# A change to a kernel

A Trainium2 kernel in raw Bass. Each change is traced through the code before it is run; then its result is given, and at the end why.

## The inputs

From the reference program:

~~~python
kernel_name = 'mk_adaln_attn_ffn_d1_seqx_r2_8c72aa'
~~~

The reference program's inputs, by name, type and shape:

~~~text
x: float32 [2, 2048, 512]
cond_1024: float32 [2, 512]
L0_cond_conv_b: float32 [512]
L0_cond_Wp: float32 [512, 128]
L0_cond_bp: float32 [128]
L0_cond_Ws: float32 [512, 64]
L0_cond_bs: float32 [64]
L0_cond_A_log: float32 [64]
L0_cond_dt_log: float32 [64]
L0_cond_Wo: float32 [64, 512]
L0_cond_bo: float32 [512]
L0_attn_ln_g: float32 [512]
L0_attn_ln_b: float32 [512]
L0_attn_W_in: float32 [512, 2048]
L0_attn_conv_w: float32 [1024, 1, 4]
L0_attn_conv_b: float32 [1024]
L0_attn_W_b: float32 [1024, 16]
L0_attn_W_c: float32 [1024, 16]
L0_attn_W_delta: float32 [1024, 1024]
L0_attn_b_delta: float32 [1024]
L0_attn_log_A: float32 [1024, 16]
L0_attn_Dp: float32 [1024]
L0_attn_W_out: float32 [1024, 512]
L0_cond2_base_layer: float32 [512, 512]
L0_cond2_w1: float32 [512, 512]
L0_cond2_b1: float32 [512]
L0_cond2_w2: float32 [512, 8192]
L0_cond2_b2: float32 [8192]
L0_cond2_ln_g: float32 [512]
L0_cond2_ln_b: float32 [512]
L0_ffn_w1: float32 [2048, 512]
L0_ffn_b1: float32 [2048]
L0_ffn_w2: float32 [512, 2048]
L0_ffn_b2: float32 [512]
~~~

## The kernel

This version passes the check below. Parts that the changes do not touch are left out, as marked.

~~~python
from contextlib import ExitStack
import concourse.bass as bass
from concourse import mybir
ALU = mybir.AluOpType
ACT = mybir.ActivationFunctionType
F32 = mybir.dt.float32
BF16 = mybir.dt.bfloat16
AX = mybir.AxisListType
P = 128
B, L, D = 2, 2048, 512
T = 256
NBLK = B * L // T
# ... lines 13 to 16 left out
ND = DI // P
NS = 16
G = 4
NG = NS // G
NQ = ND * NG
RING = 4
NPC = 2
GP = G // NPC
NCOL = NG + ND - 1
FIRST = (28, 9)
F = 2048
KF = F // P
RANK = 8
NY = N0 + 2
EPS = 1e-5
MAGIC = 12582912.0
CAP = 2.0 ** 40
V_TAP, V_CONVB, V_BP, V_BS, V_ALOG, V_DTLOG = 0, 8, 12, 13, 14, 15
V_LNG, V_LNB, V_CW, V_CB, V_BD, V_DP, V_LOGA = 16, 20, 24, 56, 64, 72, 80
# ... lines 36 to 42 stand in the diff
def jobs_of(k, bank):
    return [j for j in BANK if BANK[j] == bank and (k >= 1 or j not in BACK) and (0 <= k < NBLK or j not in TURN)
            and (k < NBLK - 1 or j in BACK + TURN)]
def jobs_before(job, k):
    bank = BANK[job]
    if isinstance(k, int):
        return sum(len(jobs_of(i, bank)) for i in range(-1, k)) + jobs_of(k, bank).index(job)
    mine = jobs_of(1, bank)
    first = len(jobs_of(-1, bank)) + len(jobs_of(0, bank))
    return len(mine) * k + (first - len(mine) + mine.index(job))
def wait(eng, sem, value):
    if isinstance(value, int) and value <= 0:
        return
    eng.wait_ge(sem, value)
def scan_phase(nc, V, big, s_big, vec, xT_in, w_p, w_s, w_o, w_in, w_bc, w_delta, w_out, f_w1, f_w2, c2_w1, c2_w2,
               lr_dram, x2_dram):
    ctx = ExitStack()
    with ctx:
# ... lines 61 to 77 left out
        half = sb("half", [P, NT + G])
# ... lines 79 to 90 left out
        ln_full = sb("lnbuf", [P, 2 * 2 * T])
        lnbuf = ln_full[:, :].rearrange("p (s t) -> p s t", s=2)
# ... lines 93 to 97 left out
        xb = sb("xb", [P, 2, ND, T])
        delta = sb("delta", [P, 2, ND, T])
# ... lines 100 to 102 left out
        ring = sb("ring", [P, RING, G, T])
# ... lines 104 to 113 left out
        chunk = [v.rearrange("p (k c) -> p k c", k=KD) for v in (
            delta[:, 0, :, :].rearrange("p a b -> p (a b)"), zs[:, 0, :, :].rearrange("p a b -> p (a b)"),
            xb[:, 0, :, :].rearrange("p a b -> p (a b)"))]
        wfree = Wtap[:, :, :, :].rearrange("p a b c -> p (a b c)")
        ct = wfree[:, 0:6 * KD].rearrange("p (i d b) -> p i d b", i=3, b=2)
        cs = wfree[:, 32:36].rearrange("p (i b) -> p i b", i=2)
        hT = wfree[:, 40:40 + 2 * KD].rearrange("p (d b) -> p d b", b=2)
        ones = wfree[:, 128:128 + P]
        xw = ln_full[0:2, 0:2 * D].rearrange("p (s c) -> p s c", s=2)
        Woc = gbuf[0:N0 + 1, :, :, :].rearrange("p a b c -> p (a b c)")
        WoTg = xdp[:, :, :].rearrange("p a b -> p (a b)")[:, 0:KD * NY].rearrange("p (d n) -> p d n", d=KD)
        MTk = ring[:, 1:RING, :, :].rearrange("p a b c -> p (a b c)")[:, 0:ND * 4 * NY]\
            .rearrange("p (m k n) -> p m k n", m=ND, k=4)
        cond = V[:, V_COND:V_COND + 2 * KD].rearrange("p (d b) -> p d b", b=2)
        NCH = 2 * RANK
        a_ps = [pb(f"a_ps{i}", [P, G, T]) for i in range(2)]
        work = [pb(f"work{i}", [P, 512]) for i in range(2)]
# ... lines 131 to 137 stand in the diff
        s_ident = sem("s_ident")
        s_zero = sem("s_zero")
        s_setA = sem("s_setA")
        s_setD = sem("s_setD")
        s_biasmm = sem("s_biasmm")
        full = [sem(f"bank_full{i}") for i in range(2)]
        free = [sem(f"bank_free{i}") for i in range(2)]
        s_e0 = sem("s_e0")
        s_tanh = sem("s_tanh")
        s_l0 = sem("s_l0")
        s_c0 = sem("s_c0")
        s_sc0 = sem("s_sc0")
        s_y0k = sem("s_y0k")
        s_stat = sem("s_stat")
        s_rstd = sem("s_rstd")
        s_yh = sem("s_yh")
# ... lines 154 to 161 left out
        s_mxc = sem("s_mxc")
# ... lines 163 to 170 left out
        s_aclr = sem("s_aclr")
        s_bl = [sem(f"s_bl{g}") for g in range(NG)]
        s_cl = [sem(f"s_cl{g}") for g in range(NG)]
        s_dexp = sem("s_dexp")
        s_dmin = sem("s_dmin")
        s_dln = sem("s_dln")
        s_delta = sem("s_delta")
        s_u = sem("s_u")
        s_bx = sem("s_bx")
# ... lines 180 to 207 left out
        def delta_ready(eng, k, dt):
            eng.wait_ge(s_delta, 2 * k + dt // (ND // 2) + 1)
# ... lines 210 to 213 left out
        def _(sp):
# ... lines 215 to 224 left out
            def step(k, par, front, back, scan):
                n = k + 1
                last = isinstance(k, int) and k == NBLK - 1
                if front and not (isinstance(k, int) and k == NBLK - 2):
                    sp.wait_ge(full[BANK["PRJ"]], jobs_before("PRJ", k) + 1)
                    sp.dma_start(xT[:, :, :], xT_in[bass.ds(n + 1, 1)].rearrange("a p k t -> (a p) k t"))\
                        .then_inc(s_xload, 16)
                if last:
                    sp.wait_ge(s_scan, NQ * k)
# ... lines 234 to 236 left out
                if back:
                    for tt in range(NT):
                        sp.wait_ge(free[BANK[f"WOUT{tt}"]], jobs_before(f"WOUT{tt}", k) + 1)
                        sp.dma_start(x2_dram[bass.ds(k - 1, 1), tt].rearrange("a p d -> (a p) d"),
                                     x2row[:, :]).then_inc(s_st[tt], 16)
                if last:
                    sp.wait_ge(full[BANK["WOUT1"]], jobs_before("WOUT1", k) + 1)
# ... lines 244 to 248 left out
                    for c in range(1, NCH):
                        if c == 1:
                            sp.wait_ge(full[BANK["WOUT1"]], jobs_before("WOUT1", k) + 1)
# ... lines 252 to 263 left out
                if front:
                    bpar = 1 - par
                    sp.wait_ge(free[BANK["BC"]], jobs_before("BC", k) + 1)
# ... lines 267 to 270 left out
                    sp.dma_start(B0[:, bpar, :], b0_dram[bpar:bpar + 1, :].to_broadcast([P, NS])).then_inc(s_b0l, 16)
                    def bload(g):
                        if scan:
                            sp.wait_ge(s_bx, NQ * n - NG + g + 1)
                        sp.dma_start(Bbc[:, G * g:G * g + G, :],
                                     bc_dram[bpar:bpar + 1, G * g:G * g + G, :].to_broadcast([P, G, T]))\
                            .then_inc(s_bl[g], 16)
                    def cload(g):
                        if scan:
                            sp.wait_ge(s_hc, NPC * (NQ * n - NG + g + 1))
                        sp.dma_start(Cbc[:, G * g:G * g + G, :],
                                     bc_dram[bpar:bpar + 1, NS + G * g:NS + G * g + G, :].to_broadcast([P, G, T]))\
# ... lines 283 to 296 left out
        def _(pool):
            nc.gpsimd.memset(ident[:, :], 1.0).then_inc(s_zero, 1)
            nc.gpsimd.memset(half[:, 0:NT], -0.5).then_inc(s_zero, 1)
            nc.gpsimd.memset(half[:, NT:NT + G], 1.0).then_inc(s_zero, 1)
# ... lines 301 to 313 left out
            ident1 = half[:, NT:NT + G].rearrange("p (g o) -> p g o", o=1)
# ... lines 315 to 317 left out
            def first_col(half, n, bp):
                if half == 0:
                    pool.wait_ge(s_b0l, 16 * n + 16)
                pool.wait_ge(s_delta, 2 * n + half + 1)
# ... lines 322 to 324 left out
                d0 = delta[:, bp, lo:hi, 0:1]
                nc.gpsimd.tensor_tensor(a0[:, :, :], d0.to_broadcast([P, ND // 2, NS]), nA[:, lo:hi, :], ALU.mult)\
                    .then_inc(s_a0, 1)
                nc.gpsimd.tensor_tensor(u0[:, :].rearrange("p (d o) -> p d o", o=1), d0, xb[:, bp, lo:hi, 0:1], ALU.mult)\
# ... lines 329 to 331 left out
                nc.gpsimd.tensor_tensor(first[:, lo:hi, :], u0[:, :].rearrange("p (d o) -> p d o", o=1)
                                        .to_broadcast([P, ND // 2, NS]),
                                        B0[:, bp, :].rearrange("p (d s) -> p d s", d=1).to_broadcast([P, ND // 2, NS]),
                                        ALU.mult).then_inc(s_a0, 1)
            def first_sum(half, n, bp):
                lo, hi = ND // 2 * half, ND // 2 * half + ND // 2
                pool.wait_ge(s_a0e, 2 * n + half + 1)
                nc.gpsimd.tensor_tensor(a0[:, :, :], a0[:, :, :], carry[:, bp, lo:hi, :], ALU.mult).then_inc(s_a0, 1)
                pool.wait_ge(s_a0, 4 * (2 * n + half) + 4)
                nc.gpsimd.tensor_tensor(first[:, lo:hi, :], first[:, lo:hi, :], a0[:, :, :], ALU.add)\
                    .then_inc(s_first, 1)
            def step(k, par, front, back, scan):
                for q in range(NQ):
# ... lines 345 to 347 left out
                    if scan and q == FIRST[1]:
                        first_col(1, k, par)
                    if scan and q == FIRST[1] + 2:
                        first_sum(1, k, par)
                    if front and q == FIRST[0]:
                        first_col(0, k + 1, 1 - par)
                    if front and q == FIRST[0] + 2:
                        first_sum(0, k + 1, 1 - par)
                    if isinstance(k, int) and k == NBLK - 1:
                        if q == 0:
                            pool.wait_ge(full[BANK["PRJ"]], jobs_before("PRJ", k - 1) + 1)
# ... lines 359 to 367 left out
                    if g == 0:
                        wait(pool, s_xb, 2 * k + (2 if dt >= ND // 2 else 1))
                        wait(pool, s_tr, NQ * k + NG * (dt - 2) + 1)
                        nc.gpsimd.tensor_tensor(xdp[:, dt % 2, :], xb[:, par, dt, :],
                                                V[:, V_DP + dt:V_DP + dt + 1].to_broadcast([P, T]), ALU.mult)\
                            .then_inc(s_xdp, 1)
                    pool.wait_ge(s_scan, NQ * k + q + 1)
                    h = ring[:, q % RING, :, :]
                    nc.gpsimd.tensor_tensor(carry[:, par, dt, G * g:G * g + G].rearrange("p (g o) -> p g o", o=1),
                                            h[:, :, T - 1:T], ident1, ALU.mult).then_inc(s_carry, 1)
                    if dt == 0:
                        pool.wait_ge(s_cl[g], 16 * k + 16)
                    pool.wait_ge(s_carry, NQ * k + q + 1)
                    for c in range(NPC):
                        hp = ring[:, q % RING, GP * c:GP * c + GP, :]
                        nc.gpsimd.tensor_tensor(hp, hp, Cbc[:, G * g + GP * c:G * g + GP * c + GP, :], ALU.mult)\
# ... lines 384 to 386 left out
        def _(act):
            act.wait_ge(s_vec, 16)
            nc.scalar.activation(sc0[0:N0, 0:2], V[0:N0, V_ALOG:V_ALOG + 2], ACT.Exp).then_inc(s_setA, 1)
            act.wait_ge(s_setD, 1)
            nc.scalar.activation(sc0[0:N0, 0:2], sc0[0:N0, 0:2], ACT.Ln, bias=1.0).then_inc(s_setA, 1)
            nc.scalar.activation(nA[:, :, :].rearrange("p a b -> p (a b)"), V[:, V_LOGA:V_LOGA + ND * NS], ACT.Exp)\
                .then_inc(s_setA, 1)
            def step(k, par, front, back, scan):
                n, fp = k + 1, 1 - par
                def take(job, step_of=k):
                    act.wait_ge(full[BANK[job]], jobs_before(job, step_of) + 1)
                    return work[BANK[job]]
                def prj():
                    ps = take("PRJ")
                    if isinstance(k, int) and k == -1:
                        act.wait_ge(s_setD, 8)
                    nc.scalar.activation(e0[:, :], ps[0:N0, 0:T], ACT.Exp, bias=sc0[0:N0, 4:5]).then_inc(s_e0, 1)
                    wait(act, s_c0, 6 * n)
                    nc.scalar.activation(c0[:, :], ps[N0:P, 0:T], ACT.Tanh, bias=sc0[N0:P, 4:5]).then_inc(s_tanh, 1)
                def prj_ln():
                    act.wait_ge(s_c0, 6 * n + 1)
                    nc.scalar.activation(e0[:, :], e0[:, :], ACT.Ln, bias=1.0).then_inc(s_l0, 1)
                def wout(tt):
# ... lines 410 to 415 left out
                    nc.scalar.activation(x2row[:, :], ps[:, :], ACT.Copy).then_inc(free[BANK[job]], 1)
                def y0scale():
                    ps = take("YT")
                    act.wait_ge(s_rstd, n + 1)
                    for tt in range(NT):
                        r = nc.scalar.activation(y0r[:, tt, 0:N0 + 1], ps[:, NY * tt:NY * tt + N0 + 1], ACT.Copy,
                                                 scale=nrm[:, 1, tt:tt + 1])
                    r.then_inc(free[BANK["YT"]], 1)
                def y0back():
                    ps = take("YB")
                    nc.scalar.activation(y0s[0:NY, fp, 0:3], y0s[0:NY, fp, T:T + 3], ACT.Copy).then_inc(s_yh, 1)
                    act.wait_ge(s_yh, n + 1)
                    nc.scalar.activation(y0s[0:NY, fp, 3:T + 3], ps[0:NY, 0:T], ACT.Copy).then_inc(free[BANK["YB"]], 1)
# ... lines 429 to 433 left out
                def mx_copy():
                    for m in range(ND):
                        act.wait_ge(s_mxp, m + 1)
                        nc.scalar.activation(Mx[0:NY, :, P * m:P * m + P],
                                             abank[2 + m % 2][0:NY, :].rearrange("p (k c) -> p k c", k=4), ACT.Copy)\
                            .then_inc(s_mxc, 1)
                def zcopy(j):
                    ps = take(f"Z{j}")
                    if j == 0:
                        wait(act, s_gate, ND * k)
                    nc.scalar.activation(zs[:, fp, j // 2, 512 * (j % 2):512 * (j % 2) + 512], ps[:, :], ACT.Copy)\
                        .then_inc(free[BANK[f"Z{j}"]], 1)
                def xcopy(j):
                    ps = take(f"XB{j}")
                    for m in range(2):
                        mt = 2 * j + m
                        r = nc.scalar.activation(xb[:, fp, mt, :], ps[:, T * m:T * m + T], ACT.Identity,
                                                 bias=V[:, V_CB + mt:V_CB + mt + 1])
                    r.then_inc(free[BANK[f"XB{j}"]], 1)
                def silu():
                    for j in (ND // 2 - 2, ND // 2 - 1):
                        act.wait_ge(free[BANK[f"XB{j}"]], jobs_before(f"XB{j}", k) + 1)
                    for i in range(2):
                        v = xb[:, fp, 4 * i:4 * i + 4, :].rearrange("p a b -> p (a b)")
                        nc.scalar.activation(v, v, ACT.Silu).then_inc(s_xb, 1)
                def zsilu():
                    for j in (2, 3):
                        act.wait_ge(free[BANK[f"Z{j}"]], jobs_before(f"Z{j}", k) + 1)
                    for tt in range(NT):
                        v = zs[:, fp, tt, :]
                        r = nc.scalar.activation(v, v, ACT.Silu)
                    r.then_inc(s_zs, 1)
                def bc():
                    ps = take("BC")
                    wait(act, s_bcw, 32 * n)
                    nc.scalar.activation(bcs[:, :], ps[0:2 * NS, 0:T], ACT.Copy).then_inc(free[BANK["BC"]], 1)
                def dexp(j, late):
                    ps = take(f"DL{j}", k - 1 if late else k)
                    b = k if late else n
                    if j >= 2:
                        act.wait_ge(s_delta, 2 * b + 1)
# ... lines 475 to 485 stand in the diff
                def first_exp(half, b):
                    act.wait_ge(s_a0, 4 * (2 * b + half) + 1)
                    v = a0[:, :, :].rearrange("p a b -> p (a b)")
                    nc.scalar.activation(v, v, ACT.Exp).then_inc(s_a0e, 1)
                def gT(pair, gp):
                    ps = take(f"GT{pair}")
                    nc.scalar.activation(xb[:, gp, 2 * pair:2 * pair + 2, :],
                                         ps[:, :].rearrange("p (m t) -> p m t", m=2), ACT.Copy)\
                        .then_inc(free[BANK[f"GT{pair}"]], 1)
                def gelu():
                    act.wait_ge(s_h, 1)
                    for m in range(KD):
                        r = nc.scalar.activation(hT[:, m, :], work[0][:, 8 + 2 * m:8 + 2 * m + 2], ACT.Gelu,
                                                 bias=V[:, V_C2B1 + m:V_C2B1 + m + 1])
                    r.then_inc(s_hT, 1)
                def rowcopy(c):
                    act.wait_ge(s_row, c + 1)
                    if c < 2:
                        act.wait_ge(s_delta, 2 * NBLK)
# ... lines 505 to 516 stand in the diff
                    dt, g = q // NG, q % NG
                    if scan and q == FIRST[1] + 3:
                        first_exp(1, k)
                    if front and q == FIRST[0] + 3:
                        first_exp(0, k + 1)
                    if isinstance(k, int) and k == -1 and q == 13:
                        mz_copy()
                        mx_copy()
                    for job in (back_plan.get(q, []) if back else []):
                        job()
                    for job in (next_plan.get(q, []) if front else []):
                        job()
                    for job in (scan_plan.get(q, []) if scan else []):
                        job()
                    if scan and q in turned:
                        gT(turned[q], par)
                    if isinstance(k, int) and k == NBLK - 1:
                        if q == 11:
                            gelu()
                        for c in range(NCH - LATE):
                            if q == min(row_slot(c) + 3, NQ):
                                rowcopy(c)
                    if isinstance(k, int) and k == NBLK and q in (3, 10):
                        rowcopy(NCH - LATE + (q > 3))
                    if q == NQ:
# ... lines 542 to 546 left out
                    if isinstance(k, int) and k == 0 and q == 0:
                        act.wait_ge(s_setD, 8)
                        act.wait_ge(s_aclr, 3)
                    wait(act, s_scan, NQ * k + q - 1)
                    for i in range(G):
                        s = G * g + i
                        r = nc.scalar.activation(a_ps[q % 2][:, i, 1:T], delta[:, par, dt, 1:T], ACT.Exp,
                                                 scale=nA[:, dt, s:s + 1])
# ... lines 555 to 557 left out
        def _(dve):
            dve.wait_ge(s_setA, 1)
            dve.tensor_scalar(sc0[0:N0, 0:2], sc0[0:N0, 0:2], CAP, None, ALU.min).then_inc(s_setD, 1)
# ... lines 561 to 564 left out
            dve.scalar_tensor_tensor(sc0[0:N0, 2:3], sc0[0:N0, 0:1], -1.0, sc0[0:N0, 1:2], ALU.mult, ALU.mult)\
                .then_inc(s_setD, 1)
            dve.wait_ge(s_setD, 3)
            dve.tensor_scalar(sc0[0:N0, 3:4], sc0[0:N0, 2:3], 1.0, None, ALU.add).then_inc(s_setD, 1)
            dve.wait_ge(s_ident, 1)
            dve.tensor_scalar(nA[:, :, :], nA[:, :, :], -1.0, None, ALU.mult).then_inc(s_setD, 1)
            dve.wait_ge(s_w[0], 16)
            for tap in range(2):
                for d in range(KD):
                    r = dve.tensor_scalar(Wtap[:, tap, d, :], Wp[:, d, :],
                                          V[:, V_TAP + 4 * tap + d:V_TAP + 4 * tap + d + 1], None, ALU.mult)
                r.then_inc(s_setD, 1)
            dve.wait_ge(s_w[2], 16)
            dve.tensor_reduce(mark[0:N0 + 1, :], Wo[0:N0 + 1, :], AX.X, ALU.add).then_inc(s_woc, 1)
            dve.wait_ge(s_woc, 1)
            dve.tensor_scalar(sc0[0:N0 + 1, 5:6], mark[0:N0 + 1, :], 1.0 / D, None, ALU.mult).then_inc(s_woc, 1)
# ... lines 581 to 584 left out
            for d in range(KD):
                r = dve.tensor_scalar(WoTg[:, d, 0:N0 + 1], abank[0][:, P * d:P * d + N0 + 1],
                                      V[:, V_LNG + d:V_LNG + d + 1], None, ALU.mult)
            r.then_inc(s_wog, 1)
            dve.wait_ge(s_biasmm, 1)
            dve.tensor_tensor(sc0[:, 4:5], work[0][:, 0:1], V[:, V_BP:V_BP + 1], ALU.add).then_inc(s_setD, 1)
            def step(k, par, front, back, scan):
                n, fp = k + 1, 1 - par
                def gates0():
                    dve.wait_ge(s_e0, n + 1)
                    dve.tensor_scalar(e0[:, :], e0[:, :], CAP, None, ALU.min).then_inc(s_c0, 1)
                def scan0():
# ... lines 597 to 599 left out
                    dve.scalar_tensor_tensor(e0[:, :], ps[0:N0, 0:T], sc0[0:N0, 4:5], e0[:, :],
                                             ALU.add, ALU.max).then_inc(s_c0, 1)
                    dve.wait_ge(s_c0, base + 2)
                    dve.wait_ge(s_tanh, n + 1)
                    dve.scalar_tensor_tensor(ps[0:N0, T:2 * T], ps[0:N0, T:2 * T], V[0:N0, V_BS:V_BS + 1], e0[:, :],
                                             ALU.add, ALU.mult).then_inc(s_c0, 1)
                    dve.wait_ge(s_c0, base + 3)
                    dve.tensor_tensor_scan(ps[0:N0, T:2 * T], sc0[0:N0, 3:4].to_broadcast([N0, T]), ps[0:N0, T:2 * T],
                                           carry0[:, fp:fp + 1], ALU.mult, ALU.add).then_inc(s_sc0, 1)
                    dve.wait_ge(s_sc0, n + 1)
                    dve.tensor_copy(carry0[:, fp:fp + 1], ps[0:N0, 2 * T - 1:2 * T]).then_inc(s_c0, 1)
                    dve.scalar_tensor_tensor(y0[0:N0, :], ps[0:N0, T:2 * T], sc0[0:N0, 1:2], c0[:, :],
                                             ALU.mult, ALU.mult).then_inc(s_c0, 1)
                    dve.wait_ge(s_c0, base + 5)
                    dve.memset(mark[:, :], 0.0).then_inc(free[BANK["PRJ"]], 1)
                def keep_y0():
                    if back:
                        dve.wait_ge(full[BANK["WOUT1"]], jobs_before("WOUT1", k) + 1)
                    dve.wait_ge(s_c0, 6 * n + 5)
                    dve.tensor_copy(y0k[:, fp, :], y0[:, :]).then_inc(s_c0, 1)
                def stats(tt):
                    job = f"WO{tt}"
                    dve.wait_ge(full[BANK[job]], jobs_before(job, k) + 1)
                    dve.bn_stats(stat[:, tt, :], work[BANK[job]][:, :]).then_inc(free[BANK[job]], 1)
                def stats_end():
                    dve.wait_ge(free[BANK["WO1"]], jobs_before("WO1", k) + 1)
                    dve.memset(mark[:, :], 0.0)
                    for tt in range(NT):
                        r = dve.bn_aggr(mv[:, tt, :], stat[:, tt, :])
                    r.then_inc(s_stat, 1)
                    dve.wait_ge(s_stat, 2 * n + 1)
                    dve.tensor_scalar(nrm[:, 0, :], mv[:, :, 1], EPS, None, ALU.add).then_inc(s_stat, 1)
                def mx_scale():
                    for m in range(ND):
                        if m % 4 == 0:
                            dve.wait_ge(s_mxt, m // 4 + 1)
                        ps = abank[m // 4][:, NY * (m % 4):NY * (m % 4) + NY]
                        for tap in range(4):
# ... lines 638 to 652 stand in the diff
                    if dt % 2 == 0 and (dt > 0 or back):
                        last = f"GT{(dt // 2 - 1) % (ND // 2)}"
                        dve.wait_ge(full[BANK[last]], jobs_before(last, k) + 1)
                    dve.tensor_tensor(gbuf[:, dt % 2, :, :], yT_ps[:, :, :], zs[:, gp, :, P * dt:P * dt + P],
                                      ALU.mult).then_inc(s_gate, 1)
                def cond_norm(part):
                    def over_d(v):
                        return v.rearrange("p (a b) -> p a b", a=1).to_broadcast([P, KD, 2])
                    if part == 0:
                        dve.wait_ge(s_csum, 1)
                        dve.tensor_scalar(cs[:, 0, :], work[0][:, 0:2], 1.0 / D, None, ALU.mult).then_inc(s_cln, 1)
                        dve.wait_ge(s_cln, 1)
                        dve.tensor_tensor(ct[:, 0, :, :], cond, over_d(cs[:, 0, :]), ALU.subtract).then_inc(s_cln, 1)
                        dve.wait_ge(s_cln, 2)
                        dve.tensor_tensor(ct[:, 1, :, :], ct[:, 0, :, :], ct[:, 0, :, :], ALU.mult)\
                            .then_inc(s_cln, 1)
                    elif part == 1:
                        dve.wait_ge(s_csum, 2)
                        dve.tensor_scalar(cs[:, 1, :], work[0][:, 2:4], 1.0 / D, EPS, ALU.mult, ALU.add)\
                            .then_inc(s_cln, 1)
                    else:
                        dve.wait_ge(s_cpow, 1)
                        dve.tensor_tensor(ct[:, 1, :, :], ct[:, 0, :, :], over_d(cs[:, 1, :]), ALU.mult)\
                            .then_inc(s_cln, 1)
                        dve.wait_ge(s_cln, 5)
                        for d in range(KD):
                            dve.tensor_scalar(ct[:, 2, d, :], ct[:, 1, d, :], V[:, V_L2G + d:V_L2G + d + 1],
# ... lines 680 to 693 stand in the diff
                    if g == 0 and dt in (0, ND // 2):
                        dve.wait_ge(s_first, 2 * k + (2 if dt else 1))
                    if dt == 0:
                        dve.tensor_reduce(Bbc[:, G * g:G * g + G, 0], first[:, 0, G * g:G * g + G]
# ... lines 698 to 708 stand in the diff
                    dve.wait_ge(s_a, NQ * k + q + 1)
                    dve.wait_ge(s_bx, NQ * k + q + 1)
                    dve.tensor_tensor_scan(ring[:, q % RING, :, :].rearrange("p g t -> p (g t)"),
                                           a_ps[q % 2][:, :, :].rearrange("p g t -> p (g t)"),
# ... lines 713 to 724 stand in the diff
                    for job in (scan_plan.get(q, []) if scan else []):
                        job()
                    for job in (next_plan.get(q, []) if front else []):
                        job()
                    if isinstance(k, int) and k == NBLK - 1 and q in (3, 5, 7):
                        cond_norm((q - 3) // 2)
                    if scan:
                        if q == 0:
                            bx(0)
                        if q + 1 < NQ:
                            bx(q + 1)
                    if back and q == 1:
                        gate(ND - 1, k - 1, fp)
                    if scan and q % NG == 1 and q > 1:
                        gate(q // NG - 1, k, par)
                    if scan:
# ... lines 741 to 743 left out
        def _(pe):
# ... lines 745 to 756 left out
            def step(k, par, front, back, scan):
                n, fp = k + 1, 1 - par
                def weights(i):
                    if isinstance(k, int) and k == -1:
                        pe.wait_ge(s_w[i], 16)
                def give(job):
                    wait(pe, free[BANK[job]], jobs_before(job, k))
                    return work[BANK[job]]
                def prj(part):
# ... lines 766 to 792 left out
                def turn_back():
                    ps = give("YB")
                    pe.wait_ge(free[BANK["YT"]], jobs_before("YT", k) + 1)
                    for tt in range(NT):
                        r = pe.transpose(ps[0:NY, P * tt:P * tt + P], y0r[:, tt, :], ident[:, :])
                    r.then_inc(full[BANK["YB"]], 1)
# ... lines 799 to 804 left out
                                r = pe.matmul(abank[half][:, NY * (m % 4):NY * (m % 4) + NY], Win[:, d, P * m:P * m + P],
                                              WoTg[:, d, :], start=(d == 0), stop=(d == KD - 1))
                        r.then_inc(s_mxt, 1)
                    for c in range(2):
                        for d in range(KD):
                            r = pe.matmul(abank[2 + c][0:NY, :], WoTg[:, d, :],
                                          Win[:, d, DI + 512 * c:DI + 512 * c + 512],
                                          start=(d == 0), stop=(d == KD - 1))
                        r.then_inc(s_mz, 1)
                def turn_m():
                    for m in range(ND):
                        pe.wait_ge(s_mxs, m + 1)
                        if m < 2:
                            pe.wait_ge(s_mzc, m + 1)
                        else:
                            pe.wait_ge(s_mxc, m - 1)
                        for tap in range(4):
# ... lines 822 to 831 stand in the diff
                        r = pe.matmul(ps[:, T * m:T * m + T], Mx[:, tap, c:c + P], y0s[:, fp, tap:tap + T],
                                      start=(tap == 0), stop=(tap == 3))
# ... lines 834 to 839 stand in the diff
                              start=True, stop=True).then_inc(full[BANK[f"Z{j}"]], 1)
                def bc():
                    ps = give("BC")
                    weights(4)
                    pe.wait_ge(s_xb, 2 * n + 2)
                    for d in range(ND):
                        r = pe.matmul(ps[0:2 * NS, 0:T], Wbc[:, d, :], xb[:, fp, d, :],
                                      start=(d == 0), stop=(d == ND - 1))
                    r.then_inc(full[BANK["BC"]], 1)
                def dl(j, part):
                    ps = work[BANK[f"DL{j}"]] if part else give(f"DL{j}")
                    if part == 0:
                        weights(5)
                    m = part // 2
                    c = P * (2 * j + m)
                    for d in range(ND // 2 * (part % 2), ND // 2 * (part % 2 + 1)):
                        r = pe.matmul(ps[:, T * m:T * m + T], Wd[:, d, c:c + P], xb[:, fp, d, :],
# ... lines 857 to 859 left out
                def wout(tt, part):
                    job = f"WOUT{tt}"
                    ps = work[BANK[job]]
                    if part == 0:
                        give(job)
                        pe.wait_ge(free[BANK["GT3"]], jobs_before("GT3", k) + 1)
                        pe.wait_ge(s_c0, 6 * k)
                        kept = y0[:, :] if isinstance(k, int) and k == NBLK else y0k[:, fp, :]
                        pe.matmul(ps[:, :], kept[:, P * tt:P * tt + P], Wo[:, :], start=True, stop=False)
                    for d in ((0, 1), (2, 3, 4), (5, 6, 7))[part]:
                        r = pe.matmul(ps[:, :], xb[:, fp, d, P * tt:P * tt + P], Wout[:, d, :],
# ... lines 871 to 873 left out
                def turn_states(q, kk):
# ... lines 875 to 881 left out
                    for i in range(G):
                        if i % GP == 0:
                            pe.wait_ge(s_hc, NPC * (NQ * kk + q) + i // GP + 1)
                        for tt in range(NT):
                            r = pe.matmul(yT_ps[:, tt, :], ring[:, q % RING, i, P * tt:P * tt + P],
                                          ident[:, :], is_transpose=True, start=False,
                                          stop=(g == NG - 1 and i == G - 1), skip_group_check=True)
                    r.then_inc(s_tr, 1)
                def turn_gated(pair, kk):
                    ps = give(f"GT{pair}")
                    pe.wait_ge(s_gate, ND * kk + 2 * pair + 2)
# ... lines 893 to 895 left out
                    r.then_inc(full[BANK[f"GT{pair}"]], 1)
                def cond_sum(part):
                    if part == 0:
                        pe.wait_ge(s_ones, 1)
                        pe.wait_ge(free[0], jobs_before("DL2", NBLK - 2) + 1)
# ... lines 901 to 905 left out
                    r.then_inc(s_csum, 1)
                def cond_h():
                    pe.wait_ge(s_cln, 9)
                    pe.wait_ge(s_cw1, 16)
                    for m in range(KD):
                        for d in range(KD):
                            r = pe.matmul(work[0][:, 8 + 2 * m:8 + 2 * m + 2], chunk[0][:, d, P * m:P * m + P],
                                          ct[:, 2, d, :], start=(d == 0), stop=(d == KD - 1))
                    r.then_inc(s_h, 1)
                def factor_row(c):
                    pe.wait_ge(s_chunk[c % 3], 16 * (c // 3) + 16)
                    if c:
                        pe.wait_ge(s_rowcp, c)
                    else:
                        pe.wait_ge(s_hT, 1)
                    for d in range(KD):
# ... lines 922 to 935 stand in the diff
                        24: [("n", dl, 2, 0)], 25: [("n", dl, 2, 1)],
                        26: [("s", turn_gated, 2, k), ("n", dl, 2, 2)], 27: [("n", dl, 2, 3)],
                        28: [("n", dl, 3, 0)], 29: [("n", dl, 3, 1)], 30: [("n", dl, 3, 2)], 31: [("n", dl, 3, 3)]}
                if isinstance(k, int) and k == 0:
                    pe.wait_ge(s_w[6], 16)
                wanted = {"b": back, "s": scan, "n": front}
                for q in range(NQ):
                    if isinstance(k, int) and k == -1 and q == 7:
                        make_m()
                    if isinstance(k, int) and k == -1 and q == 11:
                        turn_m()
                    if back and q == 0:
                        turn_states(NQ - 1, k - 1)
                    if scan and q >= 1 and q % NG == 0:
                        turn_states(q - 1, k)
                    for of, job, *which in plan.get(q, []):
                        if wanted[of]:
                            job(*which)
                    if isinstance(k, int) and k == NBLK - 1:
# ... lines 955 to 961 left out
                    if isinstance(k, int) and k == NBLK and q in (0, 7):
# ... lines 963 to 966 left out
def ffn_phase(nc, V, big, s_big, x_in, x2_dram, lr_dram, c2_b2, base, b1, b2, out):
    ctx = ExitStack()
    with ctx:
# ... lines 970 to 986 left out
        with setup:
# ... lines 988 to 1021 left out
            def _(act):
                for i, q in enumerate((q1, q2)):
                    act.wait_ge(s_big[i], 32 if i == 0 else 16)
                    nc.scalar.activation(q[:, :, :].rearrange("p a b -> p (a b)"), big[i][:, :], ACT.Abs,
                                         accum_out=mq[:, i:i + 1]).then_inc(z["abs"], 1)
                for i in range(2):
                    act.wait_ge(z["q"], 3 * i + 3)
                    for c in range(NPART):
                        v = big[i][:, PART * c:PART * c + PART]
                        nc.scalar.activation(v, v, ACT.Copy, scale=mq[:, 4 + i:5 + i], bias=MAGIC)\
# ... lines 1032 to 1050 left out
            def _(dve):
                def scales(i):
                    dve.wait_ge(z["sum"], i + 1)
                    dve.tensor_scalar(mq[:, 2 + i:3 + i], psW[:, i:i + 1], 1.0 / (D * F), EPS, ALU.mult, ALU.max)\
# ... lines 1055 to 1057 left out
                    dve.tensor_scalar(mq[:, 6 + i:7 + i], mq[:, 2 + i:3 + i], 1.0 / 127.0, None, ALU.mult)\
# ... lines 1059 to 1064 left out
                    dve.tensor_scalar(v, v, MAGIC, 1.0, ALU.subtract, ALU.min).then_inc(z["cut"], 1)
# ... lines 1066 to 1070 left out
                for b in range(2):
                    dve.tensor_tensor(lr[:, b, :, :], lr[:, b, :, :], lrb[:, :, :], ALU.add).then_inc(z["lrb"], 1)
                dve.wait_ge(s["base"], 16)
                dve.wait_ge(z["sel"], 2)
                for d in range(KD):
                    r = dve.tensor_tensor(basew[:, d, P * d:P * d + P], basew[:, d, P * d:P * d + P], ident[:, :],
                                          ALU.add)
                r.then_inc(z["eye"], 1)
                dve.wait_ge(z["eye"], 1)
                for b in range(2):
                    for d in range(KD):
                        i = KD * b + d
                        dve.wait_ge(z["lay"], i + 1)
                        dve.tensor_tensor(lay[:, b, d, :], psA[i % 2][:, :], basew[:, d, :], ALU.add)\
# ... lines 1085 to 1129 left out
        def is_tile(j):
            return not isinstance(j, int) or 0 <= j < NTILE
        def rows_of(t, j):
            return t[bass.ds(j, 1)].rearrange("a p d -> (a p) d")
        def dcount(j, p):
            return 8 * (j - p) + 16 if not isinstance(j, int) else 16 * (j // 2) + 16
# ... lines 1136 to 1154 left out
        def _(pool):
            def add(j, c):
# ... lines 1157 to 1161 left out
                nc.gpsimd.tensor_tensor(x2[:, c, :], xp[:, p, :], xx[:, p, :], ALU.add).then_inc(g["x2"], 1)
            def add_b2(j, c):
                pool.wait_ge(g["x2"], j + 1)
                wait(pool, g["or"], j - 1)
                nc.gpsimd.tensor_tensor(x2b[:, c % 2, :], x2[:, c, :], b2r[:, :], ALU.add).then_inc(g["x2b"], 1)
# ... lines 1167 to 1169 left out
            def step(j, c):
# ... lines 1171 to 1175 left out
                if is_tile(j + 5):
                    add(j + 5, (c + 1) % 4)
            for j in range(2):
                add(j, j)
# ... lines 1180 to 1241 left out
        def _(act):
# ... lines 1243 to 1246 left out
            def step(j, c):
# ... lines 1248 to 1263 left out
                if is_tile(j + 3):
                    act.wait_ge(g["p1"], 5 * (j + 3) + 5)
                    wait(act, g["qa"], j + 3)
                    nc.scalar.activation(rt[:, :], x3_ps[:, :], ACT.Copy, scale=m1[:, p, 6:7], bias=MAGIC)\
# ... lines 1268 to 1270 left out
                if is_tile(j + 1):
                    act.wait_ge(g["p2"], 5 * (j + 1) + 5)
                    wait(act, g["qh"], j + 1)
                    nc.scalar.activation(ht[:, :], hb[:, p, :], ACT.Copy, scale=m2[:, p, 6:7], bias=MAGIC)\
# ... lines 1275 to 1278 left out
        def _(dve):
            def mean_square(m, width, ssum, done, j):
                dve.wait_ge(g[ssum], j + 1)
                dve.tensor_scalar(m[:, 2:3], m[:, 0:1], 1.0 / width, EPS, ALU.mult, ALU.add).then_inc(g[done], 1)
            def factors(m, smax, done, j, wi):
# ... lines 1284 to 1286 left out
                dve.tensor_scalar(m[:, 4:5], m[:, 1:2], m[:, 3:4], 1e-5, ALU.mult, ALU.max).then_inc(g[done], 1)
                dve.wait_ge(g[done], base + 2)
                dve.reciprocal(m[:, 5:6], m[:, 4:5]).then_inc(g[done], 1)
                dve.tensor_scalar(m[:, 7:8], m[:, 4:5], mq[:, 6 + wi:7 + wi], None, ALU.mult).then_inc(g[done], 1)
                dve.wait_ge(g[done], base + 4)
                dve.tensor_scalar(m[:, 6:7], m[:, 5:6], 127.0, m[:, 3:4], ALU.mult, ALU.mult).then_inc(g[done], 1)
            def step(j, c):
                p = (c + 1) % 2
                if is_tile(j + 1):
                    dve.wait_ge(g["h"], j + 2)
                    wait(dve, g["ht"], j)
                    dve.scalar_tensor_tensor(hb[:, p, :], h_ps[:, :], m1[:, p, 7:8], b1r[:, :],
                                             ALU.mult, ALU.add).then_inc(g["hb"], 1)
# ... lines 1300 to 1329 left out
                if is_tile(j):
# ... lines 1331 to 1333 left out
                    dve.scalar_tensor_tensor(orow[:, c % 2, :], o_ps[:, :], m2[:, c % 2, 7:8], x2b[:, c % 2, :],
                                             ALU.mult, ALU.add).then_inc(g["or"], 1)
            run_steps(dve, step)
def build(nc, a):
    x2_dram = nc.dram_tensor("x2_rows", (NBLK, NT, P, D), F32, kind="Internal").ap()
    lr_dram = nc.dram_tensor("lr_rows", (2 * RANK, 2, D), F32, kind="Internal").ap()
    with ExitStack() as ctx:
        V = ctx.enter_context(nc.sbuf_tensor("V", [P, NV], F32))
# ... lines 1342 to 1395 left out
~~~

## The check

Each version is built for the chip and then run in the instruction-level simulator with its race detector on. The run must end, and the outputs must be finite and agree with the reference within bounds. A version can fail by a data race, a semaphore race, a deadlock, NaN or inf, wrong values, a read of memory that it has not written, or a refusal by the build. The simulator fills memory that was never written with NaN and refuses most reads of bytes that still belong to an earlier tile.

## Change 1, to the kernel above

~~~diff
--- before.py
+++ after.py
@@ -36,7 +36,7 @@
 V_COND, V_L2G, V_L2B, V_C2B1 = 208, 216, 220, 224
 NV = 228
 BANK = {"PRJ": 0, "GT3": 1, "WOUT0": 1, "WO0": 0, "WO1": 0, "WOUT1": 1, "YT": 0, "YB": 1, "GT0": 1,
-        "XB0": 0, "XB1": 1, "XB2": 0, "XB3": 1, "Z0": 0, "Z1": 1, "Z2": 0, "Z3": 1, "GT1": 1, "BC": 1, "DL0": 0,
+        "Z0": 0, "Z1": 1, "XB0": 0, "XB1": 1, "XB2": 0, "XB3": 1, "Z2": 0, "Z3": 1, "GT1": 1, "BC": 1, "DL0": 0,
         "DL1": 1, "GT2": 1, "DL2": 0, "DL3": 1}
 BACK = ["GT3", "WOUT0", "WOUT1"]
 TURN = ["GT0", "GT1", "GT2"]
@@ -131,7 +131,7 @@
         yT_ps = pb("yT_ps", [P, NT, P])
         abank = [a_ps[i // 2][:, 2 * (i % 2):2 * (i % 2) + 2, :].rearrange("p a b -> p (a b)") for i in range(4)]
         u_full = pb("u_ps", [P, 512])
-        u_ps = u_full[:, 0:T]
+        u_ps = u_full[:, :].rearrange("p (m t) -> p m t", m=2)
         s_vec = sem("s_vec")
         s_w = [sem(f"s_w{i}") for i in range(8)]
         s_xload = sem("s_xload")
@@ -475,11 +475,15 @@
                     for m in range(2):
                         mt = 2 * j + m
                         bias = V[:, V_BD + mt:V_BD + mt + 1]
-                        nc.scalar.activation(lnbuf[:, j % 2, T * m:T * m + T], ps[:, T * m:T * m + T], ACT.Exp,
+                        nc.scalar.activation(lnbuf[:, j % 2, T * m:T * m + T], ps[:, T * m:T * m + T], ACT.Abs,
                                              bias=bias).then_inc(s_dexp, 1)
                         r = nc.scalar.activation(delta[:, par if late else fp, mt, :], ps[:, T * m:T * m + T],
-                                                 ACT.Identity, bias=bias)
+                                                 ACT.Relu, bias=bias)
                     r.then_inc(free[BANK[f"DL{j}"]], 1)
+                def dtail(pair, late):
+                    b = k if late else n
+                    act.wait_ge(s_dexp, 8 * b + 4 * pair + 4)
+                    nc.scalar.activation(ln_full[:, :], ln_full[:, :], ACT.Exp, scale=-1.0).then_inc(s_dmin, 1)
                 def dln(pair, late):
                     act.wait_ge(s_dmin, 2 * (k if late else n) + pair + 1)
                     nc.scalar.activation(ln_full[:, :], ln_full[:, :], ACT.Ln, bias=1.0).then_inc(s_dln, 1)
@@ -505,12 +509,12 @@
                     else:
                         act.wait_ge(s_rowst[c % 2], 16 * (c // 2))
                     nc.scalar.activation(xw[:, c % 2, :], work[0][0:2, :], ACT.Copy).then_inc(s_rowcp, 1)
-                next_plan = {5: [prj], 6: [prj_ln], 12: [y0scale], 13: [y0back], 15: [lambda: xcopy(0)],
-                             16: [lambda: xcopy(1)], 17: [lambda: xcopy(2)], 18: [lambda: xcopy(3), silu],
-                             19: [lambda: zcopy(0)], 20: [lambda: zcopy(1), lambda: zcopy(2)], 21: [lambda: zcopy(3)],
-                             22: [bc], 23: [zsilu], 24: [lambda: dexp(0, False)], 26: [lambda: dexp(1, False)],
+                next_plan = {5: [prj], 6: [prj_ln], 12: [y0scale], 13: [y0back], 14: [lambda: zcopy(0), lambda: zcopy(1)], 16: [lambda: xcopy(0)],
+                             17: [lambda: xcopy(1), lambda: xcopy(2)], 18: [lambda: xcopy(3), silu],
+                             19: [lambda: zcopy(2)], 20: [lambda: zcopy(3)],
+                             22: [bc], 23: [zsilu], 24: [lambda: dexp(0, False)], 26: [lambda: dexp(1, False), lambda: dtail(0, False)],
                              27: [lambda: dln(0, False)], 30: [lambda: dexp(2, False)]}
-                scan_plan = {1: [lambda: dexp(3, True)], 6: [lambda: dln(1, True)]}
+                scan_plan = {1: [lambda: dexp(3, True), lambda: dtail(1, True)], 6: [lambda: dln(1, True)]}
                 turned = {14: 0, 21: 1, 28: 2}
                 back_plan = {6: [lambda: gT(ND // 2 - 1, fp)], 9: [lambda: wout(0)], 11: [lambda: wout(1)]}
                 for q in range(NQ + 1):
@@ -638,15 +642,12 @@
                             r = dve.tensor_scalar(MTk[:, m, tap, :], ps, V[:, V_CW + 4 * m + tap:V_CW + 4 * m + tap + 1],
                                                   None, ALU.mult)
                         r.then_inc(s_mxs, 1)
-                def dmin(pair, late):
-                    dve.wait_ge(s_dexp, 8 * (k if late else n) + 4 * pair + 4)
-                    dve.tensor_scalar(ln_full[:, :], ln_full[:, :], CAP, None, ALU.min).then_inc(s_dmin, 1)
                 def dmax(pair, late):
                     for j in (2 * pair, 2 * pair + 1):
                         dve.wait_ge(free[BANK[f"DL{j}"]], jobs_before(f"DL{j}", k - 1 if late else k) + 1)
                     dve.wait_ge(s_dln, 2 * (k if late else n) + pair + 1)
                     d = delta[:, par if late else fp, 4 * pair:4 * pair + 4, :].rearrange("p a b -> p (a b)")
-                    dve.tensor_tensor(d, d, ln_full[:, :], ALU.max).then_inc(s_delta, 1)
+                    dve.tensor_tensor(d, d, ln_full[:, :], ALU.add).then_inc(s_delta, 1)
                 def gate(dt, kk, gp):
                     dve.wait_ge(s_tr, NQ * kk + NG * dt + NG)
                     dve.wait_ge(s_zs, kk + 1)
@@ -680,14 +681,15 @@
                                               V[:, V_L2B + d:V_L2B + d + 1], ALU.mult, ALU.add).then_inc(s_cln, 1)
                 def bx(q):
                     dt, g = q // NG, q % NG
-                    if g == 0:
+                    if g == 0 and dt % 2 == 0:
                         delta_ready(dve, k, dt)
                         dve.wait_ge(s_xb, 2 * k + (2 if dt >= ND // 2 else 1))
                         wait(dve, s_bx, NQ * k + q)
-                        dve.tensor_tensor(u_ps[:, 1:T], delta[:, par, dt, 1:T], xb[:, par, dt, 1:T], ALU.mult).then_inc(s_u, 1)
+                        dve.tensor_tensor(u_ps[:, :, 1:T], delta[:, par, dt:dt + 2, 1:T], xb[:, par, dt:dt + 2, 1:T],
+                                          ALU.mult).then_inc(s_u, 1)
                         if isinstance(k, int) and k == 0:
                             dve.wait_ge(s_aclr, 1)
-                        dve.wait_ge(s_u, ND * k + dt + 1)
+                        dve.wait_ge(s_u, ND // 2 * k + dt // 2 + 1)
                     wait(dve, s_tr, NQ * k + q + 1 - RING)
                     if dt == 0:
                         dve.wait_ge(s_bl[g], 16 * k + 16)
@@ -698,11 +700,13 @@
                                           .rearrange("p (s o) -> p s o", o=1), AX.X, ALU.add).then_inc(s_col0, 1)
                         dve.wait_ge(s_col0, NCOL * k + g + 1)
                     elif g == 0:
+                        if dt % 2:
+                            dve.wait_ge(s_bx, NQ * k + q)
                         dve.tensor_reduce(Bbc[:, :, 0], first[:, dt, :].rearrange("p (s o) -> p s o", o=1), AX.X, ALU.add)\
                             .then_inc(s_col0, 1)
                         dve.wait_ge(s_col0, NCOL * k + NG + dt)
                     dve.tensor_tensor(ring[:, q % RING, :, :],
-                                      u_ps.rearrange("p (a t) -> p a t", a=1).to_broadcast([P, G, T]),
+                                      u_ps[:, dt % 2:dt % 2 + 1, :].to_broadcast([P, G, T]),
                                       Bbc[:, G * g:G * g + G, :], ALU.mult).then_inc(s_bx, 1)
                 def scans(q):
                     dt, g = q // NG, q % NG
@@ -713,12 +717,12 @@
                                            ring[:, q % RING, :, :].rearrange("p g t -> p (g t)"), 0.0,
                                            ALU.mult, ALU.add).then_inc(s_scan, 1)
                 next_plan = {4: [gates0], 5: [scan0], 6: [lambda: stats(0)], 8: [lambda: stats(1), stats_end],
-                             13: [keep_y0], 25: [lambda: dmin(0, False)], 27: [lambda: dmax(0, False)]}
-                scan_plan = {3: [lambda: dmin(1, True)], 7: [lambda: dmax(1, True)]}
+                             13: [keep_y0], 27: [lambda: dmax(0, False)]}
+                scan_plan = {7: [lambda: dmax(1, True)]}
                 for q in range(NQ):
                     if isinstance(k, int) and k == -1 and q == 12:
                         mx_scale()
-                        dve.memset(u_ps[:, 0:1], 1.0).then_inc(s_aclr, 1)
+                        dve.memset(u_ps[:, :, 0:1], 1.0).then_inc(s_aclr, 1)
                         dve.wait_ge(s_mxc, ND)
                         for i in range(2):
                             dve.memset(a_ps[i][:, :, 0:1], 0.0).then_inc(s_aclr, 1)
@@ -822,10 +826,6 @@
                             r = pe.transpose(abank[2 + m % 2][0:NY, P * tap:P * tap + P], MTk[:, m, tap, :], ident[:, :])
                         r.then_inc(s_mxp, 1)
                 def x(j, m):
-                    if j == 0 and m == 0:
-                        pe.wait_ge(free[BANK["YB"]], jobs_before("YB", k) + 1)
-                        if isinstance(k, int) and k == -1:
-                            pe.wait_ge(s_mxc, ND)
                     ps = work[BANK[f"XB{j}"]] if m else give(f"XB{j}")
                     c = P * (2 * j + m)
                     for tap in range(4):
@@ -834,6 +834,10 @@
                     if m:
                         r.then_inc(full[BANK[f"XB{j}"]], 1)
                 def z(j):
+                    if j == 0:
+                        pe.wait_ge(free[BANK["YB"]], jobs_before("YB", k) + 1)
+                        if isinstance(k, int) and k == -1:
+                            pe.wait_ge(s_mxc, ND)
                     ps = give(f"Z{j}")
                     tt, c = j // 2, 512 * (j % 2)
                     pe.matmul(ps[:, :], y0s[:, fp, 3 + P * tt:3 + P * tt + P], Mz[:, c:c + 512],
@@ -922,14 +926,14 @@
                         r = pe.matmul(work[0][0:2, :], hT[:, d, :], chunk[(c + 1) % 3][:, d, :],
                                       start=(d == 0), stop=(d == KD - 1))
                     r.then_inc(s_row, 1)
-                plan = {0: [("n", prj, 0), ("n", prj, 1)], 1: [("n", prj, 2)],
+                plan = {0: [("n", prj, 0)], 1: [("n", prj, 1)], 2: [("n", prj, 2)],
                         3: [("b", turn_gated, ND // 2 - 1, k - 1)], 4: [("b", wout, 0, 0)],
                         5: [("n", wo, 0), ("b", wout, 0, 1)], 6: [("b", wout, 0, 2), ("n", wo, 1)],
                         7: [("b", wout, 1, 0)], 8: [("b", wout, 1, 1)],
                         9: [("n", turn_y0), ("b", wout, 1, 2)], 10: [("n", turn_back)],
-                        11: [("s", turn_gated, 0, k)], 12: [("n", x, 0, 0), ("n", x, 0, 1)],
-                        13: [("n", x, 1, 0), ("n", x, 1, 1)], 14: [("n", x, 2, 0), ("n", x, 2, 1)],
-                        15: [("n", x, 3, 0), ("n", x, 3, 1)], 16: [("n", z, 0), ("n", z, 1)], 17: [("n", z, 2)],
+                        11: [("s", turn_gated, 0, k)], 12: [("n", z, 0), ("n", z, 1), ("n", x, 0, 0)],
+                        13: [("n", x, 0, 1), ("n", x, 1, 0)], 14: [("n", x, 1, 1), ("n", x, 2, 0)],
+                        15: [("n", x, 2, 1), ("n", x, 3, 0)], 16: [("n", x, 3, 1)], 17: [("n", z, 2)],
                         18: [("n", z, 3), ("s", turn_gated, 1, k)], 19: [("n", bc)],
                         20: [("n", dl, 0, 0), ("n", dl, 0, 1)], 21: [("n", dl, 0, 2), ("n", dl, 0, 3)],
                         22: [("n", dl, 1, 0), ("n", dl, 1, 1)], 23: [("n", dl, 1, 2), ("n", dl, 1, 3)],
~~~

### Trace

**Step 1. The hunks in order.**
- `BANK`: Z0 and Z1 move in front of XB0..XB3. This alters the per-bank order that `jobs_of` and `jobs_before` count for `full` and `free`.
- `u_ps`: becomes a `[P, 2, T]` view of the whole 2 KiB bank of `u_full`.
- ACT `dexp`: Exp becomes Abs and Identity becomes Relu. A new `dtail` applies Exp with scale -1 to `ln_full` and increments `s_dmin`.
- ACT plans: zcopy(0) and zcopy(1) go to q=14, xcopy(0) to 16, xcopy(1) and xcopy(2) to 17, zcopy(2) to 19, zcopy(3) to 20. `dtail` is at 26 (pair 0) and at 1 (pair 1, late).
- DVE: `dmin` is removed, and `dmax` adds instead of taking a maximum.
- DVE `bx`: u is computed once per two dt, `s_u` counts ND//2 per step, and a `s_bx` wait is added at odd dt.
- DVE plans lose `dmin`, and the memset of u column 0 covers both halves.
- PE: the YB and `s_mxc` waits move from `x` to `z(0)`. In the plan, prj is spread over q=0..2 and z(0), z(1) go to q=12 ahead of the x jobs.

**Step 2. Does the PE issue order match the new bank order?** ND is 8 and NG is 4, so NQ is 32.
- Bank 0 by `BANK`: PRJ, WO0, WO1, YT, Z0, XB0, XB2, Z2, DL0, DL2.
- Bank 1 by `BANK`: GT3, WOUT0, WOUT1, YB, GT0, Z1, XB1, XB3, Z3, GT1, BC, DL1, GT2, DL3.
- The PE plan gives GT0 at 11, Z0, Z1 and XB0 at 12, XB1 from 13, XB2 from 14, XB3 from 15, Z2 at 17, Z3 then GT1 at 18, and BC at 19.

Both banks agree.

**Step 3. Does the ACT order agree too?** Within one q, ACT runs `back_plan`, then `next_plan`, then `scan_plan`, and only then `if scan and q in turned: gT(turned[q], par)`. With `turned = {14: 0, ...}`, q=14 issues zcopy(0), zcopy(1), gT(0). On bank 1, then, ACT consumes Z1 before GT0, while PE produces GT0 before Z1. This needs numbers.

**Step 4. First trip, k=-1.** There `scan` work for the block is absent, and `jobs_of(-1, 1)` drops both BACK and TURN. It leaves YB, Z1, XB1, XB3, Z3, BC, DL1, DL3, which is 8 jobs. With no GT0 in the way, `z(1)` waits for `free[1]` of 1, which `y0back` supplies at ACT q=13. zcopy(1) at q=14 can proceed, so the prologue is free of the question.

**Step 5. Trip k=0, front and scan both present.** `jobs_of(0, 1)` is YB, GT0, Z1, XB1, XB3, Z3, GT1, BC, DL1, GT2, DL3.
- `jobs_before("YB", 0)` = 8, for GT0 it is 9, and for Z1 it is 10.
- `free[1]` reaches 8 after the late `dexp(3, True)` at ACT q=1 and 9 after `y0back` at q=13.
- PE at q=11 runs `turn_gated(0, 0)`. Its `give` waits for 9, and its transposes bring `full[1]` to 10.
- PE at q=12 reaches `z(1)`. `wait(pe, free[BANK[job]], jobs_before(job, k))` asks for `free[1] >= 10`. The tenth increment is the `free[BANK[f"GT{pair}"]]` of `gT(0, par)`.
- ACT at q=14 runs zcopy(0) on bank 0, which passes: `s_gate` is asked for 0, and Z0 was issued before z(1).
- ACT then runs zcopy(1). `act.wait_ge(full[BANK[job]], jobs_before(job, step_of) + 1)` asks for `full[1] >= 11`. The eleventh increment is the one from PE's `z(1)`.
- gT(0), which would bring `free[1]` to 10, stands behind zcopy(1) on the ACT queue.

PE therefore waits on ACT's gT(0), and ACT waits on PE's z(1). ScalarE's queue is strict FIFO according to the Trainium skill's PSUM page, so gT(0) cannot overtake.

**Step 6. Could another increment open the cycle?** The bank 1 `free` increments belong to one consumer per job, and GT0's is printed only in `gT`. PE issues nothing more on bank 1 until z(1) is through, so `full[1]` stays at 10. The old plan had no such cycle: its first bank 1 job after GT0 was XB1, copied at q=16, after gT(0) at 14. The cycle is closed and independent of timing.

**Step 7. A middle trip.** For k=5, jobs_before(Z1) still counts GT0 just before Z1, because neither BACK nor TURN is dropped. The same circular wait would arise, but k=0 comes first.

**Step 8. The moved waits in `z`.** Mz must be written before `z(0)`. At k=-1 ACT runs `mz_copy()` and then `mx_copy()`, and z(0) waits `s_mxc >= ND`, the last increments on the same FIFO engine. x(0,0) now follows z(0) on PE, so Mx and y0s are covered by the same two waits. zcopy's write of `zs[:, fp]` keeps `wait(act, s_gate, ND * k)`. No fault appears here.

**Step 9. The softplus rewrite.** relu(v) + ln(1 + exp(-|v|)) equals softplus(v), and the exponent is never positive, so the CAP clamp is not needed. `dtail` waits `s_dexp` 8b + 4·pair + 4, which counts four Abs writes per pair and 8 per block. Pair 0 runs after dexp(1) at q=26. Pair 1 runs after dexp(3) at q=1 of the next step. `dln` still waits `s_dmin` at 2b + pair + 1. `dmax` keeps its two `free` waits and the `s_dln` wait, so the Relu values have landed before the add.

**Step 10. The paired u.** For dt=4, `delta_ready` asks for 2k+2 and s_xb for 2k+2, which cover dt=4 and 5; dt=2 needs only the first half, which holds dt=3. The write at even dt waits `s_bx` NQ·k+q, so the readers of the old pair are done. At dt=1, q=4, the reduce into `Bbc[:, :, 0]` waits `s_bx` NQ·k+4, covering the reads by q=0..3, which the u write used to cover. The `s_u` target at k=0, dt=6 is 4, matching four increments per step.

The view is 512 fp32, one bank. The multiply takes u from PSUM and Bbc from SBUF, so it has one PSUM tensor input. The memset writes fp32, a legal PSUM dtype. Uses of `u_full` in the omitted lines cannot be seen.

**Step 11. The prj spread.** Parts 0, 1 and 2 are now at q=0, 1 and 2, still ahead of ACT's `prj` at q=5. On bank 0 nothing comes between them, since WO0 starts at q=5. That suspicion ends harmlessly.

**Step 12. Weighing.** The arithmetic, the new u pairing and the Mz ordering hold on the printed lines. The circular wait at k=0 occurs on every schedule: PE at `give("Z1")` needs `free[1] >= 10`, and ACT at `take("Z1")` needs `full[1] >= 11` while gT(0) is queued behind it. The forecast is that the prologue runs and the kernel hangs in the first scan step.

Verdict before the run: it deadlocks (chance of passing: 3 in 100).

### Result

The version deadlocked.

~~~text
DeadlockException: Deadlock detected!
simulate(): machine quiescent with 58 timeline(s) still parked — deadlock:
  core 0 I-1697: parked on SemWait { wait: SyncWait { sync_type: semaphore, id: 118, ant_name: Some("bank_full1"), wait_mode: sem_ge_imm, wait_value: Some(11), wait_reg: None }, receive_overhead_ns: 8 }
  core 0 I-3175: parked on SemWait { wait: SyncWait { sync_type: semaphore, id: 162, ant_name: Some("s_a"), wait_mode: sem_ge_imm, wait_value: Some(15), wait_reg: None }, receive_overhead_ns: 11 }
  core 0 I-4873: parked on SemWait { wait: SyncWait { sync_type: semaphore, id: 120, ant_name: Some("bank_free1"), wait_mode: sem_ge_imm, wait_value: Some(10), wait_reg: None }, receive_overhead_ns: 29 }
[cut]
~~~

## Trying a fix

Step 5 found it: `bank_full1` at 11 is ACT's zcopy(1), `bank_free1` at 10 is PE's z(1), and `s_a` at 15 is likely DVE's starved q=14 scan. gT(0) must precede zcopy(1); moving it to q=13 keeps the new copy plan.

~~~diff
--- before.py
+++ after.py
@@ -516,5 +516,5 @@
                              27: [lambda: dln(0, False)], 30: [lambda: dexp(2, False)]}
                 scan_plan = {1: [lambda: dexp(3, True), lambda: dtail(1, True)], 6: [lambda: dln(1, True)]}
-                turned = {14: 0, 21: 1, 28: 2}
+                turned = {13: 0, 21: 1, 28: 2}
                 back_plan = {6: [lambda: gT(ND // 2 - 1, fp)], 9: [lambda: wout(0)], 11: [lambda: wout(1)]}
                 for q in range(NQ + 1):
~~~

ACT now drains bank 1 as YB, GT0, Z1, matching PE's order. GT0 needs gate(1), issued at DVE q=9, and the bank released by y0back, which precedes gT(0) within q=13. Z3 before GT1 and DL1 before GT2 already agree. gT(0) overwrites `xb` earlier, yet still behind gate(1). The risk is a second fault hidden beyond q=14, perhaps a left-out `s_u` count or use of `u_full`. Chance of passing: 86 in 100.

The patched version passed the check.

The run confirms that ACT's copies at q=13 and q=14 now fit PE's order and that nothing behind the deadlock fails the check; the patched version was not run on a chip. The patch cures the fault by reordering one copy and adds no wait. It keeps all the edits and gives up only the old slot of `gT(0)`. No hunk was run alone, so none is proven separately. The `s_a` reading agrees with `scans(14)` at k=0.

## Why change 1 failed

The deciding rule comes from the code: each bank's consumer must free jobs in the order in which the producer takes the bank, because both engines issue in order and the producer's later job waits for the earlier one to be freed. Before the change, ACT's next bank 1 copy after YB was `gT(0)` at q=14, with XB1 only at q=16, so both orders agreed. On a chip the missing increments would never come either, so it would hang too (not run).

The trace in hindsight. The forecast was right. Step 5 decided it: its 8, 9, 10 and 11 recount correctly, and step 3 had already found the order within one q. Step 6 relies on GT0's only printed `free` increment being in `gT`; the result fits that. The run also confirms step 4, since the fault shows in the first scan step and not in the prologue. Steps 8 to 11, on the moved waits, the softplus, the paired u and the prj spread, are not settled by the deadlock itself. The patched version keeps those edits and passes, which supports them. `mz_copy` in step 8, the uses of `u_full` in step 10 and the body of `prj` in step 11 rest on left-out lines.

To carry over. When jobs that share a PSUM bank are moved between slots, write out the producer's and the consumer's order on that bank for each step, including the order of the plan lists within one slot. A consumer that takes a later job before freeing the earlier one deadlocks if both engines issue in order and the producer's later job waits for the earlier one to be freed.
